# A change to a kernel

A Trainium2 kernel in raw Bass. Each change is traced through the code before it is run; then its result is given, and at the end why.

## The inputs

The reference program's inputs, by name, type and shape:

~~~text
x: float32 [1250, 1024]
src: int32 [20000]
dst: int32 [20000]
edge_weight: float32 [20000]
L0_gnn_wenc: float32 [500, 1024]
L0_gnn_benc: float32 [500]
L0_gnn_wdec: float32 [1024, 500]
L0_gnn_bdec: float32 [1024]
L0_gnn_conv_weight: float32 [500, 500]
L0_gnn_lin_weight: float32 [500, 500]
L0_ffn_rhs: float32 [1024, 1024]
L1_gnn_W1: float32 [1024, 512]
L1_gnn_b1: float32 [512]
L1_gnn_Wg: float32 [4, 1024, 1]
L1_gnn_bg: float32 [4, 1]
L1_ffn_W_r: float32 [1024, 1024]
L1_ffn_W_k: float32 [1024, 1024]
L1_ffn_W_v: float32 [1024, 1024]
L1_ffn_mu_r: float32 [1024]
L1_ffn_mu_k: float32 [1024]
~~~

## The kernel

This version passes the check below. Parts that the changes do not touch are left out, as marked.

~~~python
from contextlib import ExitStack
import concourse.bass as bass
# ... lines 3 to 9 stand in the diff
N, D, E = 1250, 1024, 20000
TN = 125
NT = N // TN
CH = E // TN
EMB = 500
MB = EMB // TN
KD = D // 128
H = 512
STEPS = 4
W = 25
NWIN = N // W
PADN = N + W
HALF = 512
# ... lines 23 to 35 stand in the diff
          Wr_t, Wk_t, Wv_t, mu_r, mu_k, out):
    with ExitStack() as ctx:
        def sem(name):
# ... lines 39 to 47 stand in the diff
        counts = edges[:, NT:2 * NT, :]
        X = tiles(0, NT, D)
# ... lines 50 to 69 stand in the diff
        o_e = o_d + NT * H
        xin = [at(o_e + b * D, D) for b in range(2)]
        y = [at(o_e + (2 + b) * D, D) for b in range(2)]
        convw = tiles(o_e, MB, EMB)
        linw = tiles(o_e + 2 * D, MB, EMB)
        raw1 = [at(o_e + b * D, D, 128) for b in range(2)]
        qtile = at(o_e, D // 2).bitcast(BF16)
        b1_row = at(o_e, H)
        tmp = [at(o_e + D + b * H, H) for b in range(2)]
        o_f = o_e + 4 * D
        bdec_row = at(o_f, D)
        rs_row = at(o_f + D, D, 128)
# ... lines 82 to 88 stand in the diff
        e_f = columns(2, 2).rearrange("p (a c) -> p a c", a=2)
        e_w = columns(4)
        w_part = columns(5, 3).rearrange("p (a c) -> p a c", a=3)
        src_lo, s0, s1, s2, key0, key = (columns(8 + i) for i in range(6))
        base_i = columns(14).bitcast(I32)
        extremes = at(o_d, 2 * CH).rearrange("p (a c) -> p a c", a=2)
        reduced = at(o_d + 2 * CH, 2 * CH).rearrange("p (a c) -> p a c", a=2)
# ... lines 96 to 102 stand in the diff
        wr = tiles(o_l, KD, D, 128)
        wv = tiles(o_l + KD * D, KD, D, 128)
        o_m = o_l + 2 * KD * D
# ... lines 106 to 118 stand in the diff
        iota = sb("iota", [128, NT * W], BF16)
        win_start = sb("win_start", [128, NWIN])
        st = sb("st", [128, 12])
        mv = sb("mv", [128, 2])
        std = sb("std", [128, 1])
        rstd = sb("rstd", [128, 1])
        eps = sb("eps", [128, 1])
        flag = sb("flag", [128, 4])
        npass_i = sb("npass_i", [128, 1], I32)
        benc_c = sb("benc_c", [128, MB])
        deg_c = sb("deg_c", [128, NT])
        dis_c = sb("dis_c", [128, NT])
        amax = sb("amax", [128, 1])
        lscale = sb("lscale", [128, NT])
        linv = sb("linv", [128, 1])
# ... lines 134 to 140 stand in the diff
        def bank(i, n=HALF, rows=TN, o=0):
            return ps[0:rows, i, o:o + n]
        def tile_of(a, t):
            return a[:, bass.ds(t, 1), :].rearrange("p a d -> p (a d)")
        ld_edges, ld_enc, ld_conv, ld_lin, ld_dec = (sem("ld_edges"), sem("ld_enc"), sem("ld_conv"),
                                                       sem("ld_lin"), sem("ld_dec"))
        ld_x = [sem("ld_x0"), sem("ld_x1")]
        ld_X = [sem(f"ld_X{i}") for i in range(len(X_PARTS))]
        ld_raw1 = [sem("ld_raw1_0"), sem("ld_raw1_1")]
        ld_raw2 = [sem("ld_raw2_0"), sem("ld_raw2_1")]
        ld_w1, ld_b1, ld_small, ld_bdec = sem("ld_w1"), sem("ld_b1"), sem("ld_small"), sem("ld_bdec")
        ld_wg = [sem("ld_wg0"), sem("ld_wg1")]
        ld_wk, ld_wr, ld_wv = sem("ld_wk"), sem("ld_wr"), sem("ld_wv")
        consts = sem("consts")
        matrices_zero, plain_ready, part01_ready, part2_ready, deg_rows = (
            sem("matrices_zero"), sem("plain_ready"), sem("part01_ready"), sem("part2_ready"), sem("deg_rows"))
        ln_var, ln_std, ln_step, ln_out = sem("ln_var"), sem("ln_std"), sem("ln_step"), sem("ln_out")
        turned, turned_out = sem("turned"), sem("turned_out")
        prep, prep_max, npass_set, window_set = sem("prep"), sem("prep_max"), sem("npass_set"), sem("window_set")
# ... lines 160 to 166 stand in the diff
                                                    sem("rround"), sem("rq"))
        q_step, q_turned, q_copied = sem("q_step"), sem("q_turned"), sem("q_copied")
# ... lines 169 to 176 stand in the diff
        k_mm, k_relu, k_sq = sem("k_mm"), sem("k_relu"), sem("k_sq")
        r_mm, r_out, v_mm, v_prod, y_out = sem("r_mm"), sem("r_out"), sem("v_mm"), sem("v_prod"), sem("y_out")
        stored = sem("stored")
        x_t = x.rearrange("(t p) d -> p t d", p=TN)
# ... lines 181 to 187 stand in the diff
            sp.dma_start(e_int[:, 0, :], src).then_inc(ld_edges, 16)
            sp.dma_start(e_int[:, 1, :], dst).then_inc(ld_edges, 16)
            sp.dma_start(e_w, edge_w).then_inc(ld_edges, 16)
# ... lines 191 to 196 left out
            sp.dma_start(bg_row[0:TN, :], bg.partition_broadcast(TN)).then_inc(ld_small, 16)
            sp.dma_start(mu[:, 0, :], mu_k).then_inc(ld_small, 16)
            sp.dma_start(mu[:, 1, :], mu_r).then_inc(ld_small, 16)
# ... lines 200 to 207 left out
            with sp.Fori(0, KD - 1, 2) as k:
                for b in range(2):
                    sp.wait_ge(rmax, k)
                    sp.dma_start(raw1[b], tile_of(rhs_t, k + b)).then_inc(ld_raw1[b], 16)
            sp.wait_ge(mm, NG)
            for i, (t0, k) in enumerate(X_PARTS):
                sp.dma_start(X[:, t0:t0 + k, :], x_t[:, t0:t0 + k, :]).then_inc(ld_X[i], 16)
            with sp.Fori(0, KD - 1, 2) as k:
                for b in range(2):
                    sp.wait_ge(rq, k)
                    sp.dma_start(raw2[b], tile_of(rhs_t, k + b)).then_inc(ld_raw2[b], 16)
# ... lines 219 to 221 left out
            sp.dma_start(b1_row, b1.partition_broadcast(TN)).then_inc(ld_b1, 16)
            sp.wait_ge(xb_ready, NT)
            sp.dma_start(wg_row[0], Wg[0].partition_broadcast(TN)).then_inc(ld_wg[0], 16)
# ... lines 225 to 237 stand in the diff
                sp.wait_ge(y_out, 2 * t + 2)
                sp.dma_start(tile_of(out_t, t), tile_of(X, t)).then_inc(stored, 16)
            sp.wait_ge(stored, 16 * NT)
        @block.gpsimd
        def _(pool):
            pool.memset(eps[:], EPS).then_inc(consts, 1)
            pool.memset(ones[:], 1.0).then_inc(consts, 1)
            pool.memset(ident[:], 0.0).then_inc(consts, 1)
# ... lines 246 to 255 left out
            pool.partition_all_reduce(reduced, extremes, TN, bass.bass_isa.ReduceOp.max).then_inc(prep_max, 1)
# ... lines 257 to 260 left out
            with pool.Fori(0, npass) as j:
                with pool.Fori(0, CH - SLOTS + 1, SLOTS) as c:
                    for b in range(SLOTS):
                        pool.wait_ge(plain_ready, j * CH + c + b + 1)
                        pool.tensor_tensor(lo_hot[:, b, 2, 0:TN], lo_hot[:, b, 3, 0:TN],
                                           w_part[:, 2, bass.ds(c + b, 1)].to_broadcast([TN, TN]),
                                           ALU.mult).then_inc(part2_ready, 1)
            pool.wait_ge(edges_done, 1)
            pool.tensor_tensor(deg_sum_rows, counts[:, 0, 0:N], counts[:, 1, 0:N], ALU.add).then_inc(deg_rows, 1)
            for s in range(2, NT):
# ... lines 271 to 277 stand in the diff
            for t in range(NT):
                for i, (t0, _) in enumerate(X_PARTS):
                    if t == t0:
                        pool.wait_ge(ld_X[i], 16)
                pool.tensor_tensor(X[:, t, :], X[:, t, :], bdec_row, ALU.add).then_inc(xb_ready, 1)
                if t < KD:
                    pool.wait_ge(ld_raw2[t % 2], 16 * (t // 2 + 1))
                    pool.tensor_tensor(raw2[t % 2], raw2[t % 2], inv_row, ALU.mult).then_inc(rmul, 1)
# ... lines 286 to 296 stand in the diff
                    pool.tensor_tensor(kact[:, d, :], kact[:, d, :], kact[:, d, :], ALU.mult).then_inc(k_sq, 1)
        @block.vector
        def _(dve):
            def stats(xt, n):
                dve.bn_stats(st[0:TN, 0:6], xt[:, 0:HALF]).then_inc(ln_step, 1)
                dve.bn_stats(st[0:TN, 6:12], xt[:, HALF:D]).then_inc(ln_step, 1)
# ... lines 303 to 307 left out
            def normalise(dst_ap, xt):
                dve.tensor_scalar(dst_ap, xt, mv[0:TN, 0:1], rstd[0:TN, :],
                                  ALU.subtract, ALU.mult).then_inc(ln_out, 1)
# ... lines 311 to 347 left out
            then(dve.tensor_scalar(s1, reduced[:, 1, :], -1.0, flag[0:TN, 1:2], ALU.mult, ALU.mult))
            then(dve.tensor_scalar(flag[0:TN, 3:4], flag[0:TN, 1:2], -1.0, 1.0, ALU.mult, ALU.add))
            dve.wait_ge(npass_set, 1)
            npass = dve.value_load(npass_i[0:1, 0:1], min_val=1, max_val=NWIN)
            def hots(c, b):
                dve.tensor_scalar(lo_hot[:, b, 3, 0:TN], iota[0:TN, 0:TN], src_lo[:, bass.ds(c, 1)], None,
# ... lines 354 to 361 stand in the diff
                dve.tensor_tensor(window, bank(4 + b, 2 * NT * W).rearrange("p (a w) -> p a w", w=W),
                                  window, ALU.add).then_inc(chunk_added, 1)
            dve.wait_ge(turned, 2 * NT)
            dve.wait_ge(matrices_zero, 2)
            with dve.Fori(0, npass) as j:
                in_pass = [0]
# ... lines 368 to 378 stand in the diff
                step(dve.tensor_tensor(s0, s0, key0, ALU.add))
                step(dve.tensor_tensor(s0, s0, s2, ALU.mult))
                step(dve.tensor_scalar(key, s0, -1.0, None, ALU.add))
# ... lines 382 to 394 stand in the diff
                dve.wait_ge(rabs, k + 1)
                if k == 0:
                    dve.tensor_copy(rs_row, raw1[0]).then_inc(rmax, 1)
                else:
                    dve.wait_ge(rmax, k)
                    dve.tensor_tensor(rs_row, raw1[k % 2], rs_row, ALU.max).then_inc(rmax, 1)
            dve.wait_ge(deg_sum, 1)
            dve.tensor_scalar(deg_c[0:TN, :], bank(4, NT), 1.0, None, ALU.max).then_inc(deg_col, 1)
# ... lines 403 to 417 stand in the diff
            dve.reciprocal(inv_row, rs_row).then_inc(rscale, 1)
            def round_rhs(k):
                dve.wait_ge(rmul, k + 1)
                dve.tensor_scalar(raw2[k % 2], raw2[k % 2], MAGIC, None, ALU.add).then_inc(rround, 1)
                dve.wait_ge(rround, k + 1)
                dve.tensor_scalar(qR[:, k, :], raw2[k % 2], -MAGIC, None, ALU.add).then_inc(rq, 1)
            for t in range(NT):
                xt = X[:, t, :]
                dve.wait_ge(xb_ready, t + 1)
                for h in range(2):
                    dve.wait_ge(dec_mm, 2 * t + h + 1)
                    xh = xt[:, h * HALF:(h + 1) * HALF]
                    dve.tensor_tensor(xh, bank(2 * (t % 2) + h), xh, ALU.add).then_inc(dec_out, 1)
# ... lines 431 to 449 left out
            def dot_products(gt, k, t):
                for i, (dot, junk) in enumerate(((dot_a, tmp[0]), (dot_b, tmp[1]))):
                    dve.tensor_tensor_reduce(junk, gt, wg_row[k % 2][:, i * H:(i + 1) * H], 1.0, 0.0,
                                             ALU.mult, ALU.add, dot[0:TN, t:t + 1]).then_inc(dots, 1)
            def integer_tile(t):
                if t > 2:
                    dve.wait_ge(dots, 2 * t - 4)
                for h in range(2):
# ... lines 458 to 460 left out
                    dve.scalar_tensor_tensor(tmp[h], bank(h), lscale[0:TN, t:t + 1],
                                             rs_row[0:TN, h * HALF:(h + 1) * HALF], ALU.mult,
                                             ALU.mult).then_inc(int_scaled, 1)
                    dve.wait_ge(int_scaled, 2 * t + h + 1)
                    xh = X[:, t, h * HALF:(h + 1) * HALF]
                    dve.tensor_tensor(xh, xh, tmp[h], ALU.add).then_inc(x2_ready, 1)
                dve.wait_ge(x2_ready, 2 * t + 2)
                stats(X[:, t, :], t + 2 * NT)
                dve.wait_ge(turned, 2 * NT + 2 * t)
# ... lines 470 to 480 stand in the diff
            integer_tile(0)
            integer_tile(1)
            for t in range(2, NT):
                integer_tile(t)
# ... lines 485 to 529 stand in the diff
            def pair_norm(c):
                for b in range(2):
                    xt = X[:, 2 * c + b, :]
                    stats(xt, 2 * c + b + 3 * NT)
                    dve.wait_ge(pair_turned, 4 * c)
                    normalise(yl[b], xt)
            def pair_mix(c):
                for i, (mixed, ready) in enumerate(((xkT, mix_k), (xrT, mix_r))):
# ... lines 538 to 541 left out
                    for k in range(KD):
                        dve.wait_ge(part_mix, 2 * KD * c + i * KD + k + 1)
                        dve.scalar_tensor_tensor(mixed[:, k, :], xl[:, k, 1:PN + 1], mu[:, i, k:k + 1],
                                                 mixt[k % 2], ALU.mult, ALU.add).then_inc(ready, 1)
# ... lines 546 to 565 left out
        def _(act):
# ... lines 567 to 577 left out
            def weigh(c, b, i):
                act.wait_ge(plain_ready, i + 1)
                for p in range(2):
                    last = act.activation(lo_hot[:, b, p, 0:TN], lo_hot[:, b, 3, 0:TN], ACT.Copy,
                                          scale=w_part[:, p, bass.ds(c, 1)])
                last.then_inc(part01_ready, 1)
            def group_out(n):
                act.wait_ge(mm, n + 1)
                if n < 12:
                    c0, cn = COLS[n // MB]
                    m = n % MB
                    act.activation(hT[:, m, c0:c0 + cn], bank(n % 4, cn), ACT.Sigmoid,
                                   bias=benc_c[0:TN, m:m + 1]).then_inc(mm_out, 1)
# ... lines 591 to 621 left out
            def q_copy(t):
                act.wait_ge(q_turned, t + 1)
                turned_q = ps[:, 4, :].bitcast(BF16)[:, 0:KD * 126].rearrange("p (k n) -> p k n", k=KD)
                act.activation(qT[:, bass.ds(t, 1), :, :].rearrange("p t k n -> p (t k) n"),
                               turned_q[:, :, 0:TN], ACT.Copy).then_inc(q_copied, 1)
# ... lines 627 to 631 left out
            def x_copy(t):
                for half in range(2):
                    act.wait_ge(g0_mm, t)
                    act.wait_ge(turned, 2 * NT + 2 * t + half + 1)
                    act.activation(xT[:, 4 * half:4 * half + 4, :],
                                   bank(2 + half, 4 * TN, 128).rearrange("p (k n) -> p k n", k=4),
                                   ACT.Copy).then_inc(turned_out, 1)
            act.wait_ge(rq, KD)
            root(2 * NT)
            with act.Fori(0, NT - 1) as t:
# ... lines 642 to 659 stand in the diff
                        act.wait_ge(pair_turned, 4 * c + 2 * b + half + 1)
                        act.activation(xl[:, 4 * half:4 * half + 4, 1 + b * TN:1 + (b + 1) * TN],
                                       bank(2 * b + half, 4 * TN, 128).rearrange("p (k n) -> p k n", k=4),
                                       ACT.Copy).then_inc(pair_copied, 1)
                act.wait_ge(last_kept, c + 1)
                act.activation(xl[:, :, 0], last_col, ACT.Copy).then_inc(col_set, 1)
            def mix_terms(c):
                act.wait_ge(pair_copied, 4 * c + 4)
                act.wait_ge(col_set, c + 1)
                for i, ready in enumerate((mix_k, mix_r)):
                    for k in range(KD):
# ... lines 671 to 676 left out
                        act.activation(mixt[k % 2], xl[:, k, 0:PN], ACT.Copy,
                                       scale=mu[:, 2 + i, k:k + 1]).then_inc(part_mix, 1)
# ... lines 679 to 704 left out
        def _(pe):
# ... lines 706 to 728 left out
            def dense_product(i):
                if i < 12 * KD:
# ... lines 731 to 738 left out
                    last = pe.matmul(bank(n % 4, cn), wenc[:, k, m * TN:(m + 1) * TN],
# ... lines 740 to 742 left out
                else:
# ... lines 744 to 750 left out
                    last = pe.matmul(bank(n % 4, EMB), hT[:, k, t * TN:(t + 1) * TN], convw[:, k, :],
# ... lines 752 to 754 left out
            for c in range(CH):
                if c >= SLOTS:
                    pe.wait_ge(chunk_added, c - SLOTS + 1)
# ... lines 758 to 762 left out
            with pe.If(npass > 1):
                with pe.Fori(1, npass) as j:
                    with pe.Fori(0, CH - SLOTS + 1, SLOTS) as c:
                        for b in range(SLOTS):
                            pe.wait_ge(chunk_added, j * CH + c + b - SLOTS + 1)
                            chunk_product(b, j * CH + c + b)
            def degrees():
                pe.wait_ge(deg_rows, NT - 1)
                for t in range(NT):
# ... lines 772 to 783 stand in the diff
            for m in range(MB):
                for i, (c0, cn) in enumerate(COLS):
                    pe.wait_ge(mm_out, n - 3)
                    for s in range(NT):
                        pe.matmul(bank(n % 4, cn), h2[:, s, m * TN:(m + 1) * TN],
# ... lines 789 to 791 left out
                    for k in range(MB):
                        last = pe.matmul(bank(n % 4, cn), linw[:, k, m * TN:(m + 1) * TN], hT[:, k, c0:c0 + cn],
                                         start=False, stop=(k == MB - 1))
                    last.then_inc(mm, 1)
# ... lines 796 to 803 stand in the diff
                    pe.wait_ge(q_copied, t)
                for f in range(KD):
                    last = pe.transpose(ps[:, 4, :].bitcast(BF16)[:, f * 126:f * 126 + TN],
                                        qtile[:, f * 128:(f + 1) * 128], identb[0:TN, 0:TN])
                last.then_inc(q_turned, 1)
            pe.wait_ge(ld_dec, 16)
            pe.wait_ge(mm_out, NG)
            for t in range(NT):
                for h in range(2):
                    if t >= 2:
                        pe.wait_ge(dec_out, 2 * (t - 2) + h + 1)
                    for k in range(MB):
                        last = pe.matmul(bank(2 * (t % 2) + h), houtT[:, k, t * TN:(t + 1) * TN],
                                         wdec[:, k, h * HALF:(h + 1) * HALF], start=(k == 0), stop=(k == MB - 1))
                    last.then_inc(dec_mm, 1)
# ... lines 819 to 821 left out
            def integer_product(t):
                pe.wait_ge(q_copied, t + 1)
                pe.wait_ge(int_scaled, 2 * t)
                for h in range(2):
                    for k in range(KD):
                        lhs = qT[:, bass.ds(t, 1), k, :].rearrange("p t n -> p (t n)")
                        last = pe.matmul(bank(h), lhs, qR[:, k, h * HALF:(h + 1) * HALF],
                                         start=(k == 0), stop=(k == KD - 1))
                    last.then_inc(int_mm, 1)
            def graph_input(t):
                pe.wait_ge(turned_out, 2 * NT + 2 * t + 2)
                pe.wait_ge(g0_out, t)
                for k in range(KD):
                    last = pe.matmul(bank(4), xT[:, k, :], w1[:, k, :], start=(k == 0), stop=(k == KD - 1))
                last.then_inc(g0_mm, 1)
# ... lines 837 to 846 left out
            with pe.Fori(2, NT) as t:
                integer_product(t)
                graph_input(t - 2)
                turn_x(t - 1)
# ... lines 851 to 879 stand in the diff
                    turn(yl[b], (2 * b, 2 * b + 1), pair_turned)
            def pair_products(c, more):
                pe.wait_ge(pair_copied, 4 * c + 4)
                for d in range(KD):
                    if d >= 4:
                        pe.wait_ge(k_relu, KD * c + d - 3)
                    for k in range(KD):
                        if d == 0:
                            pe.wait_ge(mix_k, KD * c + k + 1)
                        last = pe.matmul(bank(d % 4, PN, 128), wk[k][:, d * 128:(d + 1) * 128], xkT[:, k, :],
                                         start=(k == 0), stop=(k == KD - 1))
                    last.then_inc(k_mm, 1)
                for b in range(2):
                    for h in range(2):
                        pe.wait_ge(r_out, 4 * c + max(2 * b + h - 1, 0))
                        for k in range(KD):
                            if b == 0 and h == 0:
                                pe.wait_ge(mix_r, KD * c + k + 1)
                            last = pe.matmul(bank(4 + h), xrT[:, k, b * TN:(b + 1) * TN],
# ... lines 899 to 903 left out
                for b in range(2):
                    for h in range(2):
                        pe.wait_ge(v_prod, 4 * c + max(2 * b + h - 1, 0))
                        for d in range(KD):
                            if b == 0 and h == 0:
                                pe.wait_ge(k_sq, KD * c + d + 1)
                            last = pe.matmul(bank(6 + h), kact[:, d, b * TN:(b + 1) * TN],
# ... lines 911 to 948 left out
~~~

## The check

Each version is built for the chip and then run in the instruction-level simulator with its race detector on. The run must end, and the outputs must be finite and agree with the reference within bounds. A version can fail by a data race, a semaphore race, a deadlock, NaN or inf, wrong values, a read of memory that it has not written, or a refusal by the build. The simulator fills memory that was never written with NaN and refuses most reads of bytes that still belong to an earlier tile. The race detector takes semaphore waits and drains, with what follows from them, as order. Queue order serves between TensorE's matmuls and transposes, except in the row-tile case below; on another engine it does not order a compute instruction's write after an earlier compute instruction's read, whatever the distance. It also counts as data races, when nothing orders them, two engines on one PSUM bank and 32-partition quadrant, reads included; two matmuls from different row tiles of one tiling mode into one bank and quadrant; and two Pool instructions in which different Q7 cores both read or both write the same 16 partitions, the cores being counted from each operand's start partition. A wait on an engine's compute instruction covers its earlier compute instructions. Most reads of SBUF or PSUM bytes last written under another tensor's name are refused, padding included.

## Change 1, to the kernel above

~~~diff
--- before.py
+++ after.py
@@ -3,7 +3,9 @@
 from concourse import mybir
 F32 = mybir.dt.float32
 BF16 = mybir.dt.bfloat16
+F32R = mybir.dt.float32r
 I32 = mybir.dt.int32
+I16 = mybir.dt.int16
 ALU = mybir.AluOpType
 ACT = mybir.ActivationFunctionType
 AX = mybir.AxisListType
@@ -23,13 +25,17 @@
 MAGIC = float(3 << 22)
 EPS = 1e-5
 COLS = [(0, 418), (418, 416), (834, 416)]
+PACK = 2048
+RING = 5
+PARTS = 3 * NT
 SLOTS = 4
 DENSE = 3 * MB * KD + NT * MB
 X_PARTS = [(0, 1), (1, 2), (3, 7)]
 GROUPS = [(0, 4), (4, 4), (8, 2)]
 PAIRS = NT // 2
 PN = 2 * TN
-ARENA = 52350
+ARENA = 52360
+SPLIT = 35744
 def group_end(n):
     return KD * min(n + 1, 12) + MB * max(n + 1 - 12, 0)
 def build(nc, x, src, dst, edge_w, wenc_t, benc, wdec_t, bdec, conv, lin_t, rhs, W1, b1, Wg, bg,
@@ -39,9 +45,17 @@
             return ctx.enter_context(nc.semaphore(name))
         def sb(name, shape, dt=F32):
             return ctx.enter_context(nc.sbuf_tensor(name, shape, dt))
-        arena = sb("arena", [128, ARENA])
+        arena_low = sb("arena_low", [128, SPLIT])
+        arena_high = sb("arena_high", [128, ARENA - SPLIT])
+        arena_base = nc.sbuf_base - 4 * ARENA
+        def own(name, off, shape, dt=F32R):
+            return nc.alloc_sbuf_tensor_at(name, shape, dt, offset=arena_base + 4 * off)
+        def aligned(off):
+            return -(-off // 8) * 8
         def at(off, n, rows=TN):
-            return arena[0:rows, off:off + n]
+            if off + n <= SPLIT:
+                return arena_low[0:rows, off:off + n]
+            return arena_high[0:rows, off - SPLIT:off - SPLIT + n]
         def tiles(off, a, b, rows=TN):
             return at(off, a * b, rows).rearrange("p (a b) -> p a b", b=b)
         edges = tiles(0, 2 * NT, PADN)
@@ -50,20 +64,27 @@
         o_tail = NT * D
         raw2 = [at(o_tail + b * D, D, 128) for b in range(2)]
         xT = tiles(o_tail, KD, TN, 128)
-        o_a = 2 * NT * PADN
+        o_a = aligned(2 * NT * PADN)
         xlnT = tiles(o_a, KD, N, 128)
         h2 = tiles(o_a, NT, EMB)
         qT = at(o_a, NT * KD * TN // 2, 128).bitcast(BF16).rearrange("p (t k n) -> p t k n", t=NT, k=KD)
-        gB = tiles(o_a, NT, H)
-        o_b = o_a + NT * H
+        counts16 = at(NT * PADN, NT * N // 2).bitcast(I16).rearrange("p (s n) -> p s n", n=N)
+        g_lo = own("g_lo", NT * PADN + NT * N // 2, [128, NT, H])
+        g_hi = own("g_hi", o_a, [128, NT, H])
+        o_b = aligned(o_a + NT * H)
         houtT = tiles(o_b, MB, N)
-        gA = tiles(o_b, NT, H)
-        o_c = o_b + NT * H
+        state = own("state", o_b, [128, NT, H], F32)[0:TN]
+        o_c = aligned(o_b + NT * H)
+        assert o_c == SPLIT
         wenc = tiles(o_c, KD, EMB, 128)
         wdec = tiles(o_c, MB, D)
         w1 = tiles(o_c, KD, H, 128)
-        mring = tiles(o_c, NT, 4 * TN)
-        diag = tiles(o_c + NT * 4 * TN, NT, TN)
+        m_scratch = own("m_scratch", o_c, [128, RING, 4 * TN], F32)
+        o_hi = aligned(o_c + RING * 4 * TN)
+        o_lo = aligned(o_hi + RING * 4 * TN)
+        m_hi = own("m_hi", o_hi, [128, RING, 4 * TN])
+        m_lo = own("m_lo", o_lo, [128, RING, 4 * TN])
+        diag = tiles(o_lo + RING * 4 * TN, NT, TN)
         o_d = o_c + KD * H
         hT = tiles(o_d, MB, N)
         qR = at(o_d, KD * D // 2, 128).bitcast(BF16).rearrange("p (k n) -> p k n", k=KD)
@@ -82,7 +103,7 @@
         inv_row = at(o_f + 2 * D, D, 128)
         wg_row = [at(o_f + b * D, D) for b in range(2)]
         deg_sum_rows = at(o_f + 2 * D, N)
-        dis_diags = tiles(o_f + 2 * D, NT, TN)
+        first_counts = at(o_f + 2 * D, N // 2).bitcast(I16)
         def columns(i, k=1):
             return at(o_f + i * CH, k * CH)
         e_int = columns(0, 2).bitcast(I32).rearrange("p (a c) -> p a c", a=2)
@@ -96,7 +117,7 @@
         as_bf16 = at(o_d + 4 * CH, CH // 2).bitcast(BF16)
         lo_hot = at(o_e + 2 * D, SLOTS * 252).bitcast(BF16).rearrange("p (b a s) -> p b a s", b=SLOTS, a=4)
         win_hot = at(o_e + 2 * D + SLOTS * 252, SLOTS * 125).bitcast(BF16).rearrange("p (b w) -> p b w", b=SLOTS)
-        wk_off = [o_tail, o_tail + D] + [o_d + 2154 + i * D for i in range(3)] + \
+        wk_off = [o_tail, o_tail + D] + [o_c + 6604 + i * D for i in range(3)] + \
                  [o_e + 2 * D, o_e + 3 * D, o_f + 2 * D]
         wk = [at(o, D, 128) for o in wk_off]
         o_l = o_tail + 2 * D
@@ -106,13 +127,13 @@
         xl = tiles(o_m, KD, PN + 1, 128)
         xkT = tiles(o_m + 2008, KD, PN, 128)
         xrT = tiles(o_m + 4008, KD, PN, 128)
-        kact = tiles(o_m + 6008, KD, PN, 128)
-        gate = [at(o_m + 8008 + b * D, D) for b in range(2)]
-        yl = [at(o_m + 10056 + b * D, D) for b in range(2)]
-        mixt = [at(o_m + 12104 + b * PN, PN, 128) for b in range(2)]
-        last_col = at(o_m + 12604, KD, 128)
+        kact = tiles(o_c, KD, PN, 128)
+        gate = [at(o_c + 2000 + b * D, D) for b in range(2)]
+        yl = [at(o_c + 4048 + b * D, D) for b in range(2)]
+        mixt = [at(o_c + 6096 + b * PN, PN, 128) for b in range(2)]
+        last_col = at(o_c + 6596, KD, 128)
         prod = tmp
-        assert o_m + 12612 <= wk_off[2] and wk_off[4] + D <= o_e + D and o_f + 3 * D <= ARENA
+        assert o_m + 6008 <= SPLIT and wk_off[4] + D <= o_e + D and o_f + 3 * D <= ARENA
         ident = sb("ident", [128, 128])
         identb = sb("identb", [128, 128], BF16)
         ones = sb("ones", [128, 128])
@@ -134,7 +155,7 @@
         qscale = sb("qscale", [128, 1])
         dot_a = sb("dot_a", [128, NT])
         dot_b = sb("dot_b", [128, NT])
-        bias_b = sb("bias_b", [128, NT])
+        bias_b = sb("bias_b", [128, STEPS * NT])
         bg_row = sb("bg_row", [128, STEPS])
         mu = sb("mu", [128, 4, KD])
         ps = ctx.enter_context(nc.psum_tensor("ps", [128, 8, HALF], F32))
@@ -160,7 +181,7 @@
         hot_ready, chunk_sum, chunk_added, edges_done = (sem("hot_ready"), sem("chunk_sum"), sem("chunk_added"),
                                                          sem("edges_done"))
         deg_sum, deg_col, deg_root, dis_set = sem("deg_sum"), sem("deg_col"), sem("deg_root"), sem("dis_set")
-        dis_diag, dis_row, norm_set = sem("dis_diag"), sem("dis_row"), sem("norm_set")
+        counts_set = sem("counts_set")
         mm, mm_out = sem("mm"), sem("mm_out")
         dec_mm, dec_out, xb_ready = sem("dec_mm"), sem("dec_out"), sem("xb_ready")
         rabs, rmax, rmax_all, rscale, rmul, rround, rq = (sem("rabs"), sem("rmax"), sem("rmax_all"), sem("rscale"), sem("rmul"),
@@ -169,8 +190,9 @@
         int_mm, int_scaled, x2_ready = sem("int_mm"), sem("int_scaled"), sem("x2_ready")
         g0_mm, g0_out, g0_added, dots = sem("g0_mm"), sem("g0_out"), sem("g0_added"), sem("dots")
         bias_set, diag_set, a_row, tanh_out = sem("bias_set"), sem("diag_set"), sem("a_row"), sem("tanh_out")
-        m_set, slot_free, g_mm, g_out, x3_ready = (sem("m_set"), sem("slot_free"), sem("g_mm"), sem("g_out"),
-                                                   sem("x3_ready"))
+        m_set, hi_set, lo_set, g_hi_set, g_lo_set = (sem("m_set"), sem("hi_set"), sem("lo_set"), sem("g_hi_set"),
+                                                     sem("g_lo_set"))
+        slot_free, g_mm, g_out, x3_ready = sem("slot_free"), sem("g_mm"), sem("g_out"), sem("x3_ready")
         mu_set, part_mix, mix_k, mix_r = sem("mu_set"), sem("part_mix"), sem("mix_k"), sem("mix_r")
         last_kept, pair_turned, pair_copied, col_set = (sem("last_kept"), sem("pair_turned"), sem("pair_copied"),
                                                         sem("col_set"))
@@ -181,7 +203,8 @@
         out_t = out.rearrange("(t p) d -> p t d", p=TN)
         rhs_t = rhs.rearrange("(k p) n -> p k n", p=128)
         NG = 12 + NT + 12
-        NM = STEPS * len(GROUPS) * NT
+        NM = STEPS * PARTS
+        part_list = [(g, t0, cnt, s) for g, (t0, cnt) in enumerate(GROUPS) for s in range(NT)]
         block = ctx.enter_context(nc.Block())
         @block.sync
         def _(sp):
@@ -225,13 +248,15 @@
             sp.wait_ge(int_scaled, 2 * NT)
             sp.dma_start(wg_row[1], Wg[1].partition_broadcast(TN)).then_inc(ld_wg[1], 16)
             sp.wait_ge(g0_out, NT)
-            for k in range(KD):
+            for k in (0, 1, 5, 6, 7):
                 sp.dma_start(wk[k], Wk_t[k * 128:(k + 1) * 128, :]).then_inc(ld_wk, 16)
             for k in range(2, STEPS):
                 sp.wait_ge(dots, 2 * NT * (k - 1))
                 sp.dma_start(wg_row[k % 2], Wg[k].partition_broadcast(TN)).then_inc(ld_wg[k % 2], 16)
             sp.wait_ge(slot_free, NM)
             sp.wait_ge(g_out, STEPS * NT)
+            for k in (2, 3, 4):
+                sp.dma_start(wk[k], Wk_t[k * 128:(k + 1) * 128, :]).then_inc(ld_wk, 16)
             sp.dma_start(wr, Wr_t.rearrange("(k p) m -> p k m", p=128)).then_inc(ld_wr, 16)
             sp.dma_start(wv, Wv_t.rearrange("(k p) m -> p k m", p=128)).then_inc(ld_wv, 16)
             with sp.Fori(0, NT) as t:
@@ -271,7 +296,7 @@
                 pool.wait_ge(deg_rows, s - 1)
                 pool.tensor_tensor(deg_sum_rows, deg_sum_rows, counts[:, s, 0:N], ALU.add).then_inc(deg_rows, 1)
             pool.wait_ge(rmax, KD)
-            pool.wait_ge(dis_row, 1)
+            pool.wait_ge(counts_set, 2)
             pool.partition_all_reduce(inv_row, rs_row, 128, bass.bass_isa.ReduceOp.absmax).then_inc(rmax_all, 1)
             pool.wait_ge(ld_bdec, 16)
             pool.wait_ge(rscale, 2)
@@ -286,11 +311,17 @@
             with pool.Fori(0, NT) as t:
                 pool.wait_ge(g0_out, t + 1)
                 xt = X[:, bass.ds(t, 1), 0:H].rearrange("p a d -> p (a d)")
-                pool.tensor_tensor(xt, xt, tile_of(gA, t), ALU.add).then_inc(g0_added, 1)
+                pool.tensor_tensor(xt, xt, tile_of(state, t), ALU.add).then_inc(g0_added, 1)
+            with pool.Fori(0, STEPS) as k:
+                for p, (g, t0, cnt, s) in enumerate(part_list):
+                    m = slice(0, cnt * TN)
+                    pool.wait_ge(hi_set, k * PARTS + p + 1)
+                    pool.tensor_tensor(m_lo[0:TN, p % RING, m], m_scratch[0:TN, p % RING, m],
+                                       m_hi[0:TN, p % RING, m].bitcast(F32), ALU.subtract).then_inc(lo_set, 1)
             with pool.Fori(0, NT) as t:
                 pool.wait_ge(g_out, (STEPS - 1) * NT + t + 1)
                 xt = X[:, bass.ds(t, 1), H:D].rearrange("p a d -> p (a d)")
-                pool.tensor_tensor(xt, xt, tile_of(gA, t), ALU.add).then_inc(x3_ready, 1)
+                pool.tensor_tensor(xt, xt, tile_of(state, t), ALU.add).then_inc(x3_ready, 1)
             with pool.Fori(0, PAIRS) as c:
                 for d in range(KD):
                     pool.wait_ge(k_relu, c * KD + d + 1)
@@ -354,8 +385,10 @@
                                   ALU.is_equal).then_inc(plain_ready, 1)
                 dve.tensor_scalar(win_hot[:, b, :], iota[0:TN, :], key[:, bass.ds(c, 1)], None,
                                   ALU.is_equal).then_inc(hot_ready, 1)
-            def add_chunk(c, b, i):
-                start = dve.value_load(base_i[0:1, bass.ds(c, 1)], min_val=0, max_val=N - 1)
+            def windows_of(c):
+                both = dve.value_load(base_i[0:1, bass.ds(c, 1)], min_val=0, max_val=PACK * N)
+                return (both & (PACK - 1)).with_bounds(min_val=0, max_val=N - 1), (both >> PACK.bit_length() - 1).with_bounds(min_val=0, max_val=N - 1)
+            def add_chunk(start, b, i):
                 dve.wait_ge(chunk_sum, i + 1)
                 dve.wait_ge(chunk_added, i)
                 window = edges[:, :, bass.ds(start, W)]
@@ -368,11 +401,13 @@
                 def step(ins):
                     in_pass[0] += 1
                     ins.then_inc(window_set, 1)
-                    dve.wait_ge(window_set, j * 9 + in_pass[0])
+                    dve.wait_ge(window_set, j * 10 + in_pass[0])
                 step(dve.tensor_scalar(flag[0:TN, 0:1], win_start[0:TN, bass.ds(j, 1)], flag[0:TN, 3:4], None,
                                        ALU.mult))
                 step(dve.tensor_scalar(s2, s1, flag[0:TN, 0:1], None, ALU.add))
                 step(dve.tensor_copy(base_i, s2))
+                step(dve.scalar_tensor_tensor(base_i[:, 0:CH - 1], s2[:, 1:CH], float(PACK), s2[:, 0:CH - 1],
+                                              ALU.mult, ALU.add))
                 step(dve.tensor_tensor(s0, e_f[:, 1, :], s2, ALU.subtract))
                 step(dve.tensor_scalar(s2, s0, -0.5, None, ALU.is_gt))
                 step(dve.scalar_tensor_tensor(s2, s0, W - 0.5, s2, ALU.is_lt, ALU.mult))
@@ -382,13 +417,15 @@
                 for c in range(SLOTS - 1):
                     hots(c, c)
                 hots(SLOTS - 1, SLOTS - 1)
-                add_chunk(0, 0, j * CH)
+                add_chunk(windows_of(0)[0], 0, j * CH)
                 with dve.Fori(SLOTS, CH - SLOTS + 1, SLOTS) as c:
                     for b in range(SLOTS):
+                        if b % 2 == 0:
+                            starts = windows_of(c + b - SLOTS + 1)
                         hots(c + b, b)
-                        add_chunk(c + b - SLOTS + 1, (b + 1) % SLOTS, j * CH + c + b - SLOTS + 1)
+                        add_chunk(starts[b % 2], (b + 1) % SLOTS, j * CH + c + b - SLOTS + 1)
                 for c in range(CH - SLOTS + 1, CH):
-                    add_chunk(c, c % SLOTS, j * CH + c)
+                    add_chunk(windows_of(c)[0], c % SLOTS, j * CH + c)
             dve.wait_ge(chunk_added, npass * CH)
             dve.memset(flag[0:TN, 0:1], 0.0).then_inc(edges_done, 1)
             for k in range(KD):
@@ -403,15 +440,12 @@
             dve.wait_ge(deg_root, 1)
             dve.reciprocal(dis_c[0:TN, :], deg_c[0:TN, :]).then_inc(dis_set, 1)
             dve.wait_ge(dis_set, 1)
-            for t in range(NT):
-                dve.tensor_scalar(dis_diags[:, t, :], ident[0:TN, 0:TN], dis_c[0:TN, t:t + 1], None,
-                                  ALU.mult).then_inc(dis_diag, 1)
-            dve.wait_ge(dis_row, 1)
-            for g, (t0, k) in enumerate(GROUPS):
-                with dve.Fori(0, NT) as s:
-                    part = counts[:, bass.ds(s, 1), t0 * TN:(t0 + k) * TN].rearrange("p a n -> p (a n)")
-                    dve.scalar_tensor_tensor(part, part, dis_c[0:TN, bass.ds(s, 1)], bank(5 + g, k * TN),
-                                             ALU.mult, ALU.mult).then_inc(norm_set, 1)
+            dve.tensor_copy(first_counts, counts[:, 0, 0:N]).then_inc(counts_set, 1)
+            dve.wait_ge(counts_set, 1)
+            dve.tensor_copy(counts16[:, 0, :], first_counts).then_inc(counts_set, 1)
+            for t in range(1, NT):
+                dve.wait_ge(counts_set, t + 1)
+                dve.tensor_copy(counts16[:, t, :], counts[:, t, 0:N]).then_inc(counts_set, 1)
             dve.wait_ge(rmax_all, 1)
             dve.tensor_scalar(rs_row, inv_row, 1e-12, 1.0 / 127.0, ALU.max, ALU.mult).then_inc(rscale, 1)
             dve.wait_ge(rscale, 1)
@@ -470,11 +504,11 @@
                 normalise(y[1], X[:, t, :])
             def graph_input(t):
                 dve.wait_ge(g0_mm, t + 1)
-                dve.tensor_tensor(gA[:, t, :], bank(4), b1_row, ALU.add).then_inc(g0_out, 1)
+                dve.tensor_tensor(state[:, t, :], bank(4), b1_row, ALU.add).then_inc(g0_out, 1)
                 dve.wait_ge(g0_out, t + 1)
                 dve.wait_ge(x2_ready, 2 * min(t + 3, NT))
                 dve.wait_ge(dots, 2 * t)
-                dot_products(gA[:, t, :], 0, t)
+                dot_products(state[:, t, :], 0, t)
             dve.wait_ge(ld_wg[0], 16)
             dve.wait_ge(ld_b1, 16)
             dve.wait_ge(q_step, 6 * NT)
@@ -485,45 +519,60 @@
                 graph_input(t - 2)
             graph_input(NT - 2)
             graph_input(NT - 1)
-            dve.wait_ge(ld_small, 48)
-            for k in range(STEPS):
-                g_in, g_next = (gA, gB) if k % 2 == 0 else (gB, gA)
-                def matrix_parts(g):
-                    t0, cnt = GROUPS[g]
-                    with dve.Fori(0, NT) as s:
-                        dve.wait_ge(tanh_out, s + (k * len(GROUPS) + g) * NT + 1)
-                        m = mring[:, bass.ds(s, 1), 0:cnt * TN].rearrange("p a n -> p (a n)")
-                        c = counts[:, bass.ds(s, 1), t0 * TN:(t0 + cnt) * TN].rearrange("p a n -> p (a n)")
-                        dve.tensor_tensor(m, m, c, ALU.mult).then_inc(m_set, 1)
-                def new_state(g):
-                    t0, cnt = GROUPS[g]
-                    for t in range(t0, t0 + cnt):
-                        if t < t0 + cnt - 1:
-                            dve.wait_ge(g_mm, k * (NT - len(GROUPS)) + t - g + 1)
-                        else:
-                            dve.wait_ge(slot_free, (k * len(GROUPS) + g + 1) * NT)
-                        dve.tensor_tensor(g_next[:, t, :], bank(t % 5), g_in[:, t, :], ALU.add).then_inc(g_out, 1)
-                    if k + 1 < STEPS:
-                        for t in range(t0, t0 + cnt):
-                            dve.wait_ge(g_out, k * NT + t + 1)
-                            dve.wait_ge(dots, 2 * ((k + 1) * NT + t))
-                            dot_products(g_next[:, t, :], k + 1, t)
-                dve.wait_ge(dots, 2 * NT * (k + 1))
-                dve.tensor_scalar(bias_b[0:TN, :], dot_b[0:TN, :], bg_row[0:TN, k:k + 1], None,
+            def bias_and_diag(k, t0, cnt):
+                dve.wait_ge(dots, 2 * (NT * k + t0 + cnt))
+                dve.tensor_scalar(bias_b[0:TN, k * NT + t0:k * NT + t0 + cnt], dot_b[0:TN, t0:t0 + cnt], bg_row[0:TN, k:k + 1], None,
                                   ALU.add).then_inc(bias_set, 1)
-                with dve.Fori(0, NT) as t:
-                    dve.tensor_scalar(tile_of(diag, t), ident[0:TN, 0:TN], dot_a[0:TN, bass.ds(t, 1)], None,
+                for t in range(t0, t0 + cnt):
+                    dve.tensor_scalar(diag[:, t, :], ident[0:TN, 0:TN], dot_a[0:TN, t:t + 1], None,
                                       ALU.mult).then_inc(diag_set, 1)
-                matrix_parts(0)
-                matrix_parts(1)
+            def matrix_part(k, p):
+                g, t0, cnt, s = part_list[p]
+                dve.wait_ge(tanh_out, k * PARTS + p + 1)
+                m = m_scratch[0:TN, p % RING, 0:cnt * TN]
+                dve.tensor_tensor(m, m, counts16[:, s, t0 * TN:(t0 + cnt) * TN], ALU.mult).then_inc(m_set, 1)
+            def low_state(k, t):
+                dve.wait_ge(g_hi_set, k * NT + t + 1)
+                dve.scalar_tensor_tensor(g_lo[0:TN, t, :], state[:, t, :], dis_c[0:TN, t:t + 1],
+                                         g_hi[0:TN, t, :].bitcast(F32), ALU.mult, ALU.subtract).then_inc(g_lo_set, 1)
+            def new_state(k, g):
+                t0, cnt = GROUPS[g]
+                if k == 0 and g == 0:
+                    dve.wait_ge(g0_added, NT)
+                for t in range(t0, t0 + cnt):
+                    if t < t0 + cnt - 1:
+                        dve.wait_ge(g_mm, k * (NT - len(GROUPS)) + t - g + 1)
+                    else:
+                        dve.wait_ge(slot_free, k * PARTS + (g + 1) * NT)
+                    dve.scalar_tensor_tensor(state[:, t, :], bank(t % 5), dis_c[0:TN, t:t + 1], state[:, t, :],
+                                             ALU.mult, ALU.add).then_inc(g_out, 1)
+            def next_inputs(k, g):
+                t0, cnt = GROUPS[g]
                 if k + 1 < STEPS:
                     dve.wait_ge(ld_wg[(k + 1) % 2], 16 * ((k + 1) // 2 + 1))
-                if k == 1:
-                    dve.wait_ge(g0_added, NT)
-                new_state(0)
-                matrix_parts(2)
-                new_state(1)
-                new_state(2)
+                    for t in range(t0, t0 + cnt):
+                        dve.wait_ge(g_out, k * NT + t + 1)
+                        dve.wait_ge(dots, 2 * ((k + 1) * NT + t))
+                        dot_products(state[:, t, :], k + 1, t)
+                    bias_and_diag(k + 1, t0, cnt)
+            dve.wait_ge(ld_small, 48)
+            for t0, cnt in GROUPS:
+                bias_and_diag(0, t0, cnt)
+            for k in range(STEPS):
+                for p in range(PARTS):
+                    if p < NT:
+                        low_state(k, p)
+                    matrix_part(k, p)
+                    if p == RING - 1 and k:
+                        new_state(k - 1, 2)
+                        next_inputs(k - 1, 2)
+                    if p == NT + RING - 1:
+                        new_state(k, 0)
+                        next_inputs(k, 0)
+                    if p == 2 * NT + RING - 1:
+                        new_state(k, 1)
+                next_inputs(k, 1)
+            new_state(STEPS - 1, 2)
             dve.wait_ge(x3_ready, NT)
             dve.tensor_scalar(mu[:, 2:4, :], mu[:, 0:2, :], -1.0, 1.0, ALU.mult, ALU.add).then_inc(mu_set, 1)
             dve.memset(last_col, 0.0).then_inc(last_kept, 1)
@@ -642,18 +691,35 @@
                 root(t + 2 * NT + 1)
                 x_copy(t)
             x_copy(NT - 1)
-            with act.Fori(0, STEPS) as k:
-                act.wait_ge(bias_set, k + 1)
-                act.wait_ge(a_row, k + 1)
-                for g, (t0, cnt) in enumerate(GROUPS):
-                    with act.Fori(0, NT) as s:
-                        if g == 0:
-                            act.wait_ge(slot_free, k * (len(GROUPS) * NT))
-                        else:
-                            act.wait_ge(slot_free, k * (len(GROUPS) * NT) + (g - 1) * NT + s + 1)
-                        m = mring[:, bass.ds(s, 1), 0:cnt * TN].rearrange("p a n -> p (a n)")
-                        act.activation(m, bank(5 + g, cnt * TN), ACT.Tanh,
-                                       bias=bias_b[0:TN, bass.ds(s, 1)]).then_inc(tanh_out, 1)
+            def high_part(k, p, first):
+                m = slice(0, part_list[p][2] * TN)
+                if p >= RING or not first:
+                    act.wait_ge(slot_free, k * PARTS + p - RING + 1)
+                act.wait_ge(m_set, k * PARTS + p + 1)
+                act.activation(m_hi[0:TN, p % RING, m], m_scratch[0:TN, p % RING, m], ACT.Copy).then_inc(hi_set, 1)
+            def step(k, first):
+                for p, (g, t0, cnt, s) in enumerate(part_list):
+                    if g == 0:
+                        if not first:
+                            act.wait_ge(g_out, k * NT + s - NT + 1)
+                            act.wait_ge(slot_free, k * PARTS + s - NT + 1)
+                        act.activation(g_hi[0:TN, s, :], state[:, s, :], ACT.Copy,
+                                       scale=dis_c[0:TN, s:s + 1]).then_inc(g_hi_set, 1)
+                        for i, (first_source, _) in enumerate(GROUPS):
+                            if s == first_source:
+                                act.wait_ge(bias_set, k * len(GROUPS) + i + 1)
+                    if s == 0:
+                        act.wait_ge(a_row, k * len(GROUPS) + g + 1)
+                    if p >= RING or not first:
+                        act.wait_ge(lo_set, k * PARTS + p - RING + 1)
+                    act.activation(m_scratch[0:TN, p % RING, 0:cnt * TN], bank(5 + g, cnt * TN), ACT.Tanh,
+                                   bias=bias_b[0:TN, k * NT + s:k * NT + s + 1]).then_inc(tanh_out, 1)
+                    if p:
+                        high_part(k, p - 1, first)
+                high_part(k, PARTS - 1, first)
+            act.wait_ge(g0_out, NT)
+            for k in range(STEPS):
+                step(k, k == 0)
             def pair_copy(c):
                 for b in range(2):
                     for half in range(2):
@@ -772,12 +838,6 @@
                     last = pe.matmul(bank(4, 1, TN, t), deg_sum_rows[:, t * TN:(t + 1) * TN], ones[0:TN, 0:1],
                                      start=True, stop=True, skip_group_check=True)
                 last.then_inc(deg_sum, 1)
-            def root_rows():
-                pe.wait_ge(dis_diag, NT)
-                for t in range(NT):
-                    last = pe.matmul(bank(5 + t // 4, TN, TN, (t % 4) * TN), ones[0:TN, 0:TN],
-                                     dis_diags[:, t, :], start=True, stop=True, skip_group_check=True)
-                last.then_inc(dis_row, 1)
             pe.wait_ge(edges_done, 1)
             n = 12 + NT
             pe.wait_ge(mm_out, n)
@@ -796,8 +856,6 @@
                     n += 1
                     if (m, i) == (1, 0):
                         degrees()
-                    if (m, i) == (1, 2):
-                        root_rows()
             def turn_q(t):
                 pe.wait_ge(q_step, 6 * t + 6)
                 if t:
@@ -851,29 +909,46 @@
             graph_input(NT - 2)
             turn_x(NT - 1)
             graph_input(NT - 1)
+            def target_row(k, g, first):
+                t0, cnt = GROUPS[g]
+                pe.wait_ge(diag_set, k * NT + t0 + cnt)
+                if not first:
+                    pe.wait_ge(tanh_out, (k - 1) * PARTS + (g + 1) * NT)
+                for d in range(cnt):
+                    last = pe.matmul(bank(5 + g, TN, TN, d * TN), ones[0:TN, 0:TN], diag[:, t0 + d, :],
+                                     start=True, stop=True, skip_group_check=True)
+                last.then_inc(a_row, 1)
+            def group_sums(k, g, first):
+                t0, cnt = GROUPS[g]
+                for s in range(NT):
+                    slot = (g * NT + s) % RING
+                    pe.wait_ge(lo_set, k * PARTS + g * NT + s + 1)
+                    if g == 0:
+                        pe.wait_ge(g_lo_set, k * NT + s + 1)
+                    for d in range(cnt):
+                        t = t0 + d
+                        if s == 0 and (t >= 5 or not first):
+                            pe.wait_ge(g_out, k * NT + t - 4)
+                        m = slice(d * TN, (d + 1) * TN)
+                        for i, (lhs, rhs_s) in enumerate(((m_hi, g_hi), (m_hi, g_lo), (m_lo, g_hi))):
+                            last = pe.matmul(bank(t % 5), lhs[0:TN, slot, m], rhs_s[0:TN, s, :],
+                                             start=(s == 0 and i == 0), stop=(s == NT - 1 and i == 2))
+                        if s == NT - 1 and d < cnt - 1:
+                            last.then_inc(g_mm, 1)
+                    last.then_inc(slot_free, 1)
             pe.wait_ge(g0_out, NT)
-            with pe.Fori(0, STEPS, 2) as k2:
-                for i in range(2):
-                    k = k2 + i
-                    g_in = (gA, gB)[i]
-                    pe.wait_ge(diag_set, k * NT + NT)
-                    pe.wait_ge(tanh_out, k * (len(GROUPS) * NT))
-                    for t in range(NT):
-                        last = pe.matmul(bank(5 + t // 4, TN, TN, (t % 4) * TN), ones[0:TN, 0:TN], diag[:, t, :],
-                                         start=True, stop=True, skip_group_check=True)
-                    last.then_inc(a_row, 1)
-                    for g, (t0, cnt) in enumerate(GROUPS):
-                        for s in range(NT):
-                            pe.wait_ge(m_set, k * (len(GROUPS) * NT) + g * NT + s + 1)
-                            for d in range(cnt):
-                                t = t0 + d
-                                if s == 0 and t >= 5:
-                                    pe.wait_ge(g_out, k * NT + t - 4)
-                                last = pe.matmul(bank(t % 5), mring[:, s, d * TN:(d + 1) * TN], g_in[:, s, :],
-                                                 start=(s == 0), stop=(s == NT - 1))
-                                if s == NT - 1 and d < cnt - 1:
-                                    last.then_inc(g_mm, 1)
-                            last.then_inc(slot_free, 1)
+            for g in range(len(GROUPS)):
+                target_row(0, g, True)
+            group_sums(0, 0, True)
+            group_sums(0, 1, True)
+            with pe.Fori(1, STEPS) as k:
+                target_row(k, 0, False)
+                group_sums(k - 1, 2, False)
+                target_row(k, 1, False)
+                group_sums(k, 0, False)
+                target_row(k, 2, False)
+                group_sums(k, 1, False)
+            group_sums(STEPS - 1, 2, False)
             def turn_pair(c):
                 for b in range(2):
                     pe.wait_ge(ln_out, 2 * c + 3 * NT + b + 1)
~~~

### Trace

1. The hunks, in order.
- `F32R`, `I16`, `PACK`, `RING = 5`, `PARTS = 30`; `ARENA = 52360`, `SPLIT = 35744`.
- The arena becomes `arena_low` and `arena_high`; `own` places named tensors at arena offsets.
- `counts16`, `g_lo`, `g_hi`, `state` replace `gA`, `gB`; `m_scratch`, `m_hi`, `m_lo` replace `mring`; `diag` moves.
- `first_counts` replaces `dis_diags`; `wk_off[2:5]`, `kact`, `gate`, `yl`, `mixt`, `last_col` move to `o_c`; `bias_b` grows.
- New semaphores `counts_set`, `hi_set`, `lo_set`, `g_hi_set`, `g_lo_set`; `dis_row`, `dis_diag`, `norm_set` go.
- SP splits the `wk` loads. Pool waits on `counts_set`, reads `state`, writes `m_lo`.
- DVE packs two window starts, packs counts to int16, updates `state` in place.
- ACT and PE step loops are rewritten over banks 0-4 and 5-7; `root_rows` goes.

2. Offsets in words. `o_tail` = 10240, `o_a` = aligned(25500) = 25504, `o_b` = 30624, `o_c` = 35744 = `SPLIT`. `o_d` = 39840, `o_e` = 44960, `o_f` = 49056, and `o_f + 2*D + N` = 52354 ≤ 52360. `counts16` covers 12750..19000. `g_lo` covers 19000..24120, `g_hi` 25504..30624, `state` 30624..35744. `o_hi` = 38248, `o_lo` = 40752, `diag` 43252..44502, below `tmp` at 45984. Does an `at` range straddle `SPLIT`? `xlnT` ends at 35504 and `houtT` at 35624. `o_l` = 12288, `o_m` = 28672, `xrT` ends at 34680. None crosses. The arena grows by 40 bytes and `bias_b` by 120; whether the SBUF total fits is left open, as the usable limit of the builder is not given exactly.

3. `wk[2..4]` = 42348..45420, over `m_lo` and `diag`. Their loads now follow `sp.wait_ge(slot_free, NM)` and `sp.wait_ge(g_out, STEPS * NT)`, and the last `slot_free` matmul follows every `diag` matmul in TensorE queue order. `wk[4]` ends below `tmp` at 45984. The early loads 0, 1, 5, 6, 7 keep their places and their wait. Eight loads still give `ld_wk` 128; the wait on it is left out.

4. Names. Each `own` tensor is written under its own name before it is read: `state` by `graph_input`, `g_hi` by ACT, `g_lo` by `low_state`, `m_scratch` by tanh, `m_hi` by `high_part`, `m_lo` by Pool, always on `0:TN` and the `0:cnt*TN` columns. Later `wr`, `wv`, `xl`, `kact`, `gate`, `yl`, `mixt` and `last_col` reuse those bytes under the arena names; `wr`, `wv` are written by DMA, `last_col` by memset, `xl[:, :, 0]` by the `col_set` copy. The writers of `gate` are left out. The 4-word gap 25500..25504 lies inside `wv`, which the DMA fills whole.

5. Packing. The new `step` makes ten per pass: four printed before `s0`, three in the hunk context, three after, matching `j * 10`. The packed value is at most 1249*2048+1249 ≈ 2.56 million, below 2^24, so exact in fp32. The loop calls `windows_of(c + b - 3)` for b = 0, 2: at c = 4 columns 1 and 3, serving chunks 1,2 and 3,4; at c = 156 columns 153, 155. Tail chunks 157, 158, 159 use the low part; column 159 holds the plain copy. `>>` binds looser than `-`, so the shift is 12 − 1 = 11. The indices agree.

6. `counts16[t]` occupies 12750+625t onward. For t = 1 that is 13375..14000, below `counts[1]` at 14025; in general the end 12750+625(t+1) stays below 12750+1275t for t ≥ 1. Tile 0 goes through `first_counts`, each copy after the first waiting on `counts_set`. Do the copies follow Pool's reads of `counts`? `dve.wait_ge(deg_sum, 1)` follows `pe.wait_ge(deg_rows, NT - 1)`, and it also covers PE's read of `deg_sum_rows` under `first_counts`. `inv_row` is written after `counts_set` 2, when `first_counts` has been read. Is int16 adequate? The old code scaled `counts` by degree roots, and `degrees` sums them, so they are edge counts; the weighted parts are slots 0-2 of `lo_hot`, and which half each reaches is left out. The normalisation now enters as `dis_c[s]` in `g_hi` and `dis_c[t]` in `new_state`, the same product.

7. Ring `m_scratch`. Tanh at global part q waits `lo_set` q−4, Pool's read of part q−5; Pool waited `hi_set`, which covers ACT's read and DVE's `m_set`. `m_hi` at q waits `slot_free` q−4 (PE read of q−5), and Pool's read is covered by the tanh wait earlier on ACT. `m_lo` at q follows `hi_set` q+1, hence `slot_free` q−4. Since 30 is a multiple of 5 the slots line up across steps.

8. `state`, `g_hi`, `g_lo`. ACT's write of `g_hi[s]` at step k waits `slot_free` k*30+s−9: the last reader is part (k−1)*30+20+s, count k*30+s−9. `g_lo[s]` follows `g_hi_set`. `new_state(k,g)` writes `state[t]` after `g_mm` or `slot_free`, which follow `g_lo_set` in group 0 of step k, covering ACT's and DVE's reads. The earlier `dot_products` read is covered by the `dots` wait in `bias_and_diag`. At step 0 `act.wait_ge(g0_out, NT)` orders the first read, and `g0_added` orders Pool's read before the first update.

9. Deadlock at the step boundary. PE runs `target_row(k,0)` before `group_sums(k-1,2)`. It needs `diag_set` k*10+4, issued at DVE part 14 of step k−1, which needs only group 0 sums, and `tanh_out` (k−1)*30+10. `group_sums(k-1,2)` at s = 0, t = 9 waits `g_out` (k−1)*10+5, that is `new_state(k-1,1)` at DVE part 24. Parts 20..24 need tanh 24, which needs `lo_set` of part 19; `high_part(24)` needs `slot_free` of part 19. Five slots suffice. At step k, ACT s = 0..4 needs `slot_free` of part 20+s, reachable. DVE part 4 then runs `new_state(k-1,2)`, needing all of group 2, whose parts ACT finished in the step before. ACT s = 4 waits `bias_set` 3k+2, from `next_inputs(k-1,1)` at the end of step k−1; s = 8 waits `g_out` and `bias_set` 3k+3 from DVE part 4. `target_row(k,1)` and `(k,2)` need `diag_set` from those same points. `group_sums(k,0)` waits `g_out` k*10+t−4, up to k*10−1 for t = 3; bank 3 last held t = 8, count (k−1)*10+9, equal. No cycle appears. Increment orders of `g_out`, `dots`, `bias_set`, `diag_set` stay 0,1,2 per step.

10. `diag` rewrite against PE's earlier read. `bias_and_diag(k+1, g)` follows `new_state(k,g)`, whose waits cover PE matmuls after `target_row(k,g)`. `dot_a`, `dot_b` are rewritten by `dot_products(k+1,t)` after DVE read them in `bias_and_diag(k)`. `diag_set` is waited by `target_row(k,g)`, which precedes the sums `new_state(k,g)` waits on; the bias read is earlier on DVE and covered. `tmp` junk writes are chained by `dots`.

11. Banks. Bank 5+g: PE rewrites it after `tanh_out` (k−1)*30+(g+1)*10, and ACT reads after `a_row` 3k+g+1. DVE reads bank t%5 while PE may write other banks; t = 4 (bank 4) and t = 5..7 wait `g_out` of t−5. For t = 4 at k ≥ 1 the wait is k*10, the count of t = 9. Each of banks 0-4 holds one group at a time, with `start` on its first matmul. Bank 4 at step 0 follows `pe.wait_ge(g0_out, NT)`.

12. First writes over older data. `m_scratch` lies over `w1`, `g_hi` over `qT`, `m_lo` and `diag` over `qR` (39840..43936). ACT starts after `g0_out` NT, after the last PE `graph_input`; DVE's `diag` writes follow `g0_mm` NT. `g_lo` overwrites `counts` long after the copies. `wg_row[k]` reload waits `dots` 2*NT*(k−1)... for k = 2 that is 20, when step-0 dots are done; the reader of `wg_row[0]` at step 2 waits `ld_wg`.

13. Operands. `F32R` outputs come from ACT, DVE and Pool and feed matmuls; whether each engine may write float32r, the Trainium skill does not say. Pool touches only SBUF, same start partition.

14. No printed line yields a fault. The riskiest access is the in-place `state` update, closed by `pe.wait_ge(g_lo_set, k * NT + s + 1)` through `g_mm` and `slot_free`. Remaining risk lies in the float32r and aliased-tensor rules. A pass is expected.

Verdict before the run: it passes the check (chance of passing: 62 in 100).

### Result

The version passed the check.

## Why change 1 passed

A near version read memory that it had not written, or went out of bounds:

~~~text
RuntimeError: Attempt to read data for sbuf tensor state_51 (id: 9) accessed memory that's potentially conflicting with
  - arena (line 46, 
~~~

From that version to this one (the hunks that bear on the fault; 6 others are left out):

~~~diff
--- before.py
+++ after.py
@@ -70,7 +74,7 @@
         o_b = aligned(o_a + NT * H)
         houtT = tiles(o_b, MB, N)
-        gA = tiles(o_b, NT, H)
-        state = own("state", o_b, [128, NT, H], F32)
+        state = own("state", o_b, [128, NT, H], F32)[0:TN]
         o_c = aligned(o_b + NT * H)
+        assert o_c == SPLIT
         wenc = tiles(o_c, KD, EMB, 128)
         wdec = tiles(o_c, MB, D)
@@ -308,5 +312,5 @@
                 pool.wait_ge(g0_out, t + 1)
                 xt = X[:, bass.ds(t, 1), 0:H].rearrange("p a d -> p (a d)")
-                pool.tensor_tensor(xt, xt, tile_of(gA, t), ALU.add).then_inc(g0_added, 1)
+                pool.tensor_tensor(xt, xt, tile_of(state, t), ALU.add).then_inc(g0_added, 1)
             with pool.Fori(0, STEPS) as k:
                 for p, (g, t0, cnt, s) in enumerate(part_list):
@@ -318,5 +322,5 @@
                 pool.wait_ge(g_out, (STEPS - 1) * NT + t + 1)
                 xt = X[:, bass.ds(t, 1), H:D].rearrange("p a d -> p (a d)")
-                pool.tensor_tensor(xt, xt, tile_of(gA, t), ALU.add).then_inc(x3_ready, 1)
+                pool.tensor_tensor(xt, xt, tile_of(state, t), ALU.add).then_inc(x3_ready, 1)
             with pool.Fori(0, PAIRS) as c:
                 for d in range(KD):
@@ -501,9 +505,9 @@
             def graph_input(t):
                 dve.wait_ge(g0_mm, t + 1)
-                dve.tensor_tensor(gA[:, t, :], bank(4), b1_row, ALU.add).then_inc(g0_out, 1)
+                dve.tensor_tensor(state[:, t, :], bank(4), b1_row, ALU.add).then_inc(g0_out, 1)
                 dve.wait_ge(g0_out, t + 1)
                 dve.wait_ge(x2_ready, 2 * min(t + 3, NT))
                 dve.wait_ge(dots, 2 * t)
-                dot_products(gA[:, t, :], 0, t)
+                dot_products(state[:, t, :], 0, t)
             dve.wait_ge(ld_wg[0], 16)
             dve.wait_ge(ld_b1, 16)
@@ -530,5 +534,5 @@
             def low_state(k, t):
                 dve.wait_ge(g_hi_set, k * NT + t + 1)
-                dve.scalar_tensor_tensor(g_lo[0:TN, t, :], state[0:TN, t, :], dis_c[0:TN, t:t + 1],
+                dve.scalar_tensor_tensor(g_lo[0:TN, t, :], state[:, t, :], dis_c[0:TN, t:t + 1],
                                          g_hi[0:TN, t, :].bitcast(F32), ALU.mult, ALU.subtract).then_inc(g_lo_set, 1)
             def new_state(k, g):
@@ -541,5 +545,5 @@
                     else:
                         dve.wait_ge(slot_free, k * PARTS + (g + 1) * NT)
-                    dve.scalar_tensor_tensor(gA[:, t, :], bank(t % 5), dis_c[0:TN, t:t + 1], gA[:, t, :],
+                    dve.scalar_tensor_tensor(state[:, t, :], bank(t % 5), dis_c[0:TN, t:t + 1], state[:, t, :],
                                              ALU.mult, ALU.add).then_inc(g_out, 1)
             def next_inputs(k, g):
@@ -550,5 +554,5 @@
                         dve.wait_ge(g_out, k * NT + t + 1)
                         dve.wait_ge(dots, 2 * ((k + 1) * NT + t))
-                        dot_products(gA[:, t, :], k + 1, t)
+                        dot_products(state[:, t, :], k + 1, t)
                     bias_and_diag(k + 1, t0, cnt)
             dve.wait_ge(ld_small, 48)
@@ -700,5 +704,5 @@
                             act.wait_ge(g_out, k * NT + s - NT + 1)
                             act.wait_ge(slot_free, k * PARTS + s - NT + 1)
-                        act.activation(g_hi[0:TN, s, :], state[0:TN, s, :], ACT.Copy,
+                        act.activation(g_hi[0:TN, s, :], state[:, s, :], ACT.Copy,
                                        scale=dis_c[0:TN, s:s + 1]).then_inc(g_hi_set, 1)
                         for i, (first_source, _) in enumerate(GROUPS):
~~~

The fragile place is the new `own` tensors, which lie on arena bytes under separate names. The check's rule decides the case: most reads of bytes last written under another tensor's name are refused. The message shows it, `state_51` conflicting with `arena`.

The near version kept both `gA = tiles(o_b, NT, H)` and `state = own("state", o_b, ...)` on words 30624..35744. `graph_input` and `new_state` wrote through `gA`, under the name `arena`, while ACT's `g_hi` copy and `low_state` read `state[0:TN, ...]`. The refused read is likely ACT's copy at s = 0, because `low_state` waits on `g_hi_set` first; the printed part of the message names no instruction. Order was sound, through `act.wait_ge(g0_out, NT)`; only the name differed.

This version drops `gA`. `dve.tensor_tensor(state[:, t, :], bank(4), b1_row, ALU.add)` writes each of the ten tiles under `state` on partitions `0:TN` before that tile is first read. `new_state`, `dot_products` and both Pool adds use the same name.

In the original kernel `gA` was written and read through `arena` alone, which protected it. Both names address the same bytes, so the near fault likely would not harm a chip; not run.

The trace in hindsight. Step 4 decided it, naming `graph_input` as the writer of `state` under its own name. Step 14 ranked the in-place update riskiest and left aliasing as a residual doubt, though the near version failed on the name.

Left-out lines or guesses: step 3 (the `ld_wk` wait), step 4 (writers of `gate`), step 6 (that `counts` holds integers fit for int16).

The result settles for the build and the simulator: the space left open in step 2, the float32r outputs of step 13, and the int16 values on these inputs. The chip is not run.

To carry over. When a change places a separately named tensor over arena bytes, check that every write and read of that buffer moves to the new name, and that a write under it covers the partitions and columns of the first read.
